# A change to a kernel

A Trainium2 kernel in Tile. Each change is traced through the code before it is run; then its result is given, and at the end why.

## The inputs

From the reference program:

~~~python
kernel_name = 'mk_conv_attn_hybrid_d4_conv_nhwc96_1f976d'
~~~

The reference program's inputs, by name, type and shape:

~~~text
x: float32 [4, 64, 64, 96]
L0_conv_in_proj_w: float32 [384, 96]
L0_conv_conv_w: float32 [192, 1, 3, 3]
L0_conv_conv_b: float32 [192]
L0_conv_x_proj_weight: float32 [4, 38, 192]
L0_conv_dt_projs_weight: float32 [4, 192, 6]
L0_conv_dt_projs_bias: float32 [4, 192]
L0_conv_A_logs: float32 [768, 16]
L0_conv_Ds: float32 [768]
L0_conv_out_norm_w: float32 [192]
L0_conv_out_norm_b: float32 [192]
L0_conv_out_proj_w: float32 [96, 192]
L1_conv_in_proj_w: float32 [768, 192]
L1_conv_conv_w: float32 [384, 1, 3, 3]
L1_conv_conv_b: float32 [384]
L1_conv_x_proj_w: float32 [4, 44, 384]
L1_conv_dt_w: float32 [4, 384, 12]
L1_conv_dt_b: float32 [4, 384]
L1_conv_A_logs: float32 [1536, 16]
L1_conv_Ds: float32 [1536]
L1_conv_out_norm_w: float32 [384]
L1_conv_out_norm_b: float32 [384]
L1_conv_out_proj_w: float32 [192, 384]
L2_attn_Wqkv: float32 [96, 288]
L2_attn_bqkv: float32 [288]
L2_attn_Wff: float32 [96, 96]
L2_attn_bff: float32 [96]
L2_ffn_W1: float32 [384, 96]
L2_ffn_b1: float32 [384]
L2_ffn_W2: float32 [96, 384]
L2_ffn_b2: float32 [96]
L3_attn_Wqkv: float32 [96, 288]
L3_attn_bqkv: float32 [288]
L3_attn_Wff: float32 [96, 96]
L3_attn_bff: float32 [96]
L3_ffn_W1: float32 [384, 96]
L3_ffn_b1: float32 [384]
L3_ffn_W2: float32 [96, 384]
L3_ffn_b2: float32 [96]
~~~

## The kernel

This version passes the check below. Parts that the changes do not touch are left out, as marked.

~~~python
from contextlib import ExitStack
import concourse.bass as bass
import concourse.tile as tile
from concourse import mybir
F32 = mybir.dt.float32
F16 = mybir.dt.float16
F8 = mybir.dt.float8e5
AF = mybir.ActivationFunctionType
ALU = mybir.AluOpType
AX = mybir.AxisListType
PSUM = bass.MemoryType.PSUM
DRAM = bass.MemoryType.DRAM
NB, HH, WW, CH = 4, 64, 64, 96
# ... lines 14 to 45 stand in the diff
        def load(name, shape):
            t = pool.tile(list(shape), F32, name=f"{cfg.pre}_{name}", tag=name)
# ... lines 48 to 112 stand in the diff
                    )
# ... lines 114 to 120 stand in the diff
                        nc.tensor.matmul(
                            pc[:, :n].rearrange("p (r w) -> p r w", w=W),
                            self.diag[:, c, t, :],
                            pad[:, r0 + dy : r0 + dy + r, dx : dx + W],
# ... lines 125 to 286 stand in the diff
                    nc.tensor.matmul(pm[:, :n], self.mean_w, yv[:, c, :], start=(c == 0), stop=(c == C - 1))
                for c in range(C):
                    nc.vector.tensor_tensor(yv[:, c, :], yv[:, c, :], pm[:, :n], ALU.subtract)
                sq = wp.tile([P, C, 512], F32, name=f"sq_{nm}", tag="sq")
                nc.scalar.activation(sq[:, :, :n], yv, AF.Square)
                pv = ps.tile([P, 512], F32, name=f"pv_{nm}", tag="pv")
                for c in range(C):
                    nc.tensor.matmul(pv[:, :n], self.mean_w, sq[:, c, :n], start=(c == 0), stop=(c == C - 1))
                rs = wp.tile([P, 512], F32, name=f"rs_{nm}", tag="rs")
                nc.scalar.activation(rs[:, :n], pv[:, :n], AF.Sqrt, bias=self.eps)
                nc.vector.reciprocal(rs[:, :n], rs[:, :n])
# ... lines 298 to 385 stand in the diff
    with ExitStack() as ctx:
        w = {k[3:]: v for k, v in ins.items() if k.startswith("l1_")}
        blk = Block(tc, ctx, cfg, w, ident, dram)
        cp = ctx.enter_context(tc.tile_pool(name="l1c", bufs=1))
        cst = {}
        for name in ("fw", "fh_re", "fh_im", "ih_re", "ih_im", "iw_re", "iw_im"):
            cst[name] = cp.tile(list(consts[name].shape), F32, name=f"c_{name}", tag=name)
            nc.sync.dma_start(out=cst[name], in_=consts[name])
        for b in range(NB):
            xin = blk.keep_tile("xin", (CH, 2, cfg.L), b)
            image = x0[b].rearrange("(h w) c -> w h c", w=WW)
            with (
                tc.tile_pool(name=f"ff{b}", bufs=1) as fp,
                tc.tile_pool(name=f"ffps{b}", bufs=2, space=PSUM) as fps,
            ):
                xw = fp.tile([WW, HH, CH], F32, name=f"xw_{b}", tag="xw")
                nc.sync.dma_start(out=xw, in_=image)
                z = fp.tile([HH, 2 * WF, CH], F32, name=f"z_{b}", tag="z")
                for c0 in range(0, CH, 6):
                    pz = fps.tile([HH, 6, 2 * WF], F32, name=f"pfz_{b}_{c0}", tag="pfz")
                    for i in range(6):
                        nc.tensor.matmul(pz[:, i, :], xw[:, :, c0 + i], cst["fw"], start=True, stop=True)
                    nc.any.tensor_copy(z[:, :, c0 : c0 + 6], pz.rearrange("p c k -> p k c"))
                for k0 in range(0, WF, 4):
                    nk = min(4, WF - k0)
                    px = fps.tile([CH, 4, 2, HH], F32, name=f"pfx_{b}_{k0}", tag="pfx")
                    for i in range(nk):
                        o = px[:, i, :, :].rearrange("p r h -> p (r h)")
                        nc.tensor.matmul(o, z[:, k0 + i, :], cst["fh_re"], start=True, stop=False)
                        nc.tensor.matmul(o, z[:, WF + k0 + i, :], cst["fh_im"], start=False, stop=True)
                    for r in range(2):
                        nc.any.tensor_copy(
# ... lines 418 to 427 stand in the diff
                    tc.tile_pool(name=f"f1ps{b}", bufs=2, space=PSUM) as ps,
# ... lines 429 to 446 stand in the diff
                                po[:, :m, :],
                            )
                        k0 += nk
                with (
                    tc.tile_pool(name=f"fi{b}", bufs=2) as ip,
                    tc.tile_pool(name=f"fips{b}", bufs=2, space=PSUM) as ips,
                ):
                    v = op.tile([WF, 2, HH, CH], F32, name=f"v_{b}", tag="v")
                    for c0 in range(0, CH, 4):
                        pv = ips.tile([WF, 4, 2, HH], F32, name=f"piv_{b}_{c0}", tag="piv")
                        for i in range(4):
                            o = pv[:, i, :, :].rearrange("p r h -> p (r h)")
                            nc.tensor.matmul(o, att[:, :, 0, c0 + i], cst["ih_re"], start=True, stop=False)
                            nc.tensor.matmul(o, att[:, :, 1, c0 + i], cst["ih_im"], start=False, stop=True)
                        for r in range(2):
                            nc.any.tensor_copy(
                                v[:, r, :, c0 : c0 + 4].rearrange("p h c -> p c h"), pv[:, :, r, :]
                            )
                    HC = 16
                    for h0 in range(0, HH, HC):
                        xr = ip.tile([WW, HC, CH], F32, name=f"xr1_{b}_{h0}", tag="xr1")
                        nc.sync.dma_start(out=xr, in_=image[:, h0 : h0 + HC, :])
                        for i0 in range(0, HC, 4):
                            po = ips.tile([WW, 4, CH], F32, name=f"pio_{b}_{h0}_{i0}", tag="pio")
# ... lines 471 to 489 left out
    nc.scalar.activation(s, s, AF.Sqrt, bias=eps, scale=1.0 / CH)
# ... lines 491 to 493 left out
def token_layers(tc, ins, consts, ident, x1, out):
    nc = tc.nc
    with ExitStack() as ctx:
        cp = ctx.enter_context(tc.tile_pool(name="tkc", bufs=1))
        eps = cp.tile([128, 1], F32, name="tk_eps", tag="eps")
# ... lines 499 to 532 left out
        wp = ctx.enter_context(tc.tile_pool(name="tkw", bufs=2))
        ps = ctx.enter_context(tc.tile_pool(name="tkps", bufs=2, space=PSUM))
        for b in range(NB):
            x = tp.tile([128, NT, CH], F32, name=f"tok_{b}", tag="tok")
            nc.sync.dma_start(out=x, in_=x1[b].rearrange("(p t) c -> p t c", t=NT))
            for ly, d in zip((2, 3), wts):
# ... lines 539 to 568 left out
                wo = wp.tile([CH + 1, CH], F32, name=f"wo_{nm}", tag="wo")
                nc.sync.dma_start(out=wo[CH : CH + 1, :], in_=d["bff"])
                nc.vector.tensor_copy(wo[:CH, :], pw)
                for g in range(NT // 4):
# ... lines 573 to 578 left out
                    po = ps.tile([128, 4, CH], F32, name=f"pao_{nm}_{g}", tag="po")
# ... lines 580 to 583 left out
                xn = layer_norm(nc, wp, x, eps, nm + "f")
                for g in range(NT // 4):
# ... lines 586 to 600 left out
                    po = ps.tile([128, 4, CH], F32, name=f"pfo_{nm}_{g}", tag="po")
# ... lines 602 to 621 left out
def build(tc, ins, consts, out):
    nc = tc.nc
    with (
        tc.tile_pool(name="const", bufs=1) as cp,
        tc.tile_pool(name="dram", bufs=1, space=DRAM) as dram,
    ):
        ident = cp.tile([128, 128], F32, name="ident", tag="ident")
        nc.sync.dma_start(out=ident, in_=consts["ident"])
        x0 = [dram.tile([LTOK, CH], F32, name=f"x0_{b}", tag=f"x0_{b}") for b in range(NB)]
# ... lines 631 to 633 left out
        token_layers(tc, ins, consts, ident, x1, out)
def _constants(np):
    n, k = np.arange(WW), np.arange(WF)
    aw = 2 * np.pi * (np.outer(n, k) % WW) / WW
    cw, sw = np.cos(aw), np.sin(aw)
    sw[:, 0] = sw[:, WF - 1] = 0.0
    ah = 2 * np.pi * (np.outer(n, n) % HH) / HH
    ch, sh = np.cos(ah), np.sin(ah)
    rw, rh = 1 / np.sqrt(WW), 1 / np.sqrt(HH)
    fold = np.where((k == 0) | (k == WF - 1), 1.0, 2.0)[:, None]
    g = np.arange(CH)
    c = {
        "ident": np.eye(128),
        "group": (g[:, None] // 3 == g[None, :] // 3) / 3.0,
        "head_mask": (g[:, None] // 16 == g[None, :] // 16) * 16**-0.5,
        "fw": np.concatenate([cw, -sw], 1) * rw,
        "fh_re": np.concatenate([ch, -sh], 1) * rh,
        "fh_im": np.concatenate([sh, ch], 1) * rh,
        "ih_re": np.concatenate([ch, sh], 1) * rh,
        "ih_im": np.concatenate([-sh, ch], 1) * rh,
        "iw_re": cw.T * fold * rw,
        "iw_im": -sw.T * fold * rw,
# ... lines 656 to 683 stand in the diff
def kernel(**inputs):
    import numpy as np
    import concourse.bacc as bacc
    from concourse.bass_utils import run_bass_kernel_spmd
    a = {k: np.asarray(v) for k, v in inputs.items()}
    data = {
        "x": a["x"].reshape(NB, LTOK, CH),
        "xT": a["x"].reshape(NB, LTOK, CH).transpose(0, 2, 1),
    }
    for cfg, pre, names in (
        (CFG0, "L0_conv_", ("x_proj_weight", "dt_projs_weight", "dt_projs_bias")),
        (CFG1, "L1_conv_", ("x_proj_w", "dt_w", "dt_b")),
    ):
        g = {k[len(pre) :]: v for k, v in a.items() if k.startswith(pre)}
        g.update({new: g[old] for new, old in zip(("x_proj", "dt_w", "dt_b"), names)})
        data.update({f"{cfg.pre}_{k}": v for k, v in _block_inputs(np, cfg, g).items()})
    for ly in (2, 3):
        at, ff = f"L{ly}_attn_", f"L{ly}_ffn_"
        data[f"l{ly}_wqkv"] = np.concatenate([a[at + "Wqkv"], a[at + "bqkv"][None]])
        data[f"l{ly}_wff"] = a[at + "Wff"]
        data[f"l{ly}_bff"] = a[at + "bff"][None]
        data[f"l{ly}_w1"] = a[ff + "W1"].T
# ... lines 706 to 709 left out
    arrays, ins, consts = {}, {}, {}
# ... lines 711 to 722 left out
~~~

## The check

Each version is built for the chip and then run in the instruction-level simulator with its race detector on. The run must end, and the outputs must be finite and agree with the reference within bounds. A version can fail by a data race, a semaphore race, a deadlock, NaN or inf, wrong values, a read of memory that it has not written, or a refusal by the build. The simulator fills memory that was never written with NaN and refuses most reads of bytes that still belong to an earlier tile. Tile gives a tile its slot at its first write; tiles of one tag take their slots in the order in which the code first writes them, while other ready work may be reordered; a deadlock over slots is found when the kernel is built.

## Change 1, to the kernel above

~~~diff
--- before.py
+++ after.py
@@ -14,32 +14,33 @@
 LTOK = HH * WW
 WF = WW // 2 + 1
 NST = 16
+C, P = 3, 128
 class Cfg:
-    def __init__(self, pre, P, C, KI, H, W, R, seg_len, sub_lens, rows, out_cols, eps):
+    def __init__(self, pre, NI, KI, H, W, R, seg_len, sub_len, rows, out_cols, eps):
         self.pre = pre
-        self.P, self.C, self.KI = P, C, KI
-        self.DI = P * C
+        self.NI, self.PI, self.KI = NI, P // NI, KI
+        self.DI = C * self.PI
         self.H, self.W, self.L = H, W, H * W
         self.R, self.M = R, R + 2 * NST
-        self.seg_len, self.sub_lens = seg_len, sub_lens
+        self.seg_len, self.sub_len = seg_len, sub_len
         self.nseg = self.L // seg_len
+        self.nsub = seg_len // sub_len
         self.rows = rows
         self.out_cols = out_cols
         self.eps = eps
-CFG0 = Cfg("l0", 96, 2, 1, HH, WW, 6, 1024, (512, 512), [8] * 8, None, 1e-5)
-CFG1 = Cfg("l1", 128, 3, 2, HH, WF, 12, 704, (384, 320), [13, 13, 13, 13, 12], (7, 7, 7, 6, 6), 1e-5)
-def columns(t, idx, cfg, wh, start, n):
-    a = t[:, idx, :]
-    if not wh:
-        return a[:, start : start + n].rearrange("p (a b) -> p a b", a=1)
-    w0, nw = start // cfg.H, n // cfg.H
-    return a.rearrange("p (h w) -> p w h", w=cfg.W)[:, w0 : w0 + nw, :]
+CFG0 = Cfg("l0", 2, 1, HH, WW, 6, 1024, 512, [8] * 8, None, 1e-5)
+CFG1 = Cfg("l1", 1, 2, HH, WF, 12, 704, 352, [13, 13, 13, 13, 12], (7, 7, 7, 6, 6), 1e-5)
+NBLK = 4
+def by_column(flat, cfg):
+    return flat.rearrange("p (h w) -> p w h", w=cfg.W)
+def by_row(flat, cfg):
+    return flat.rearrange("p (w h) -> p h w", h=cfg.H)
 def shaped(flat, like):
     return flat.rearrange("p (a b) -> p a b", a=like.shape[1])
 class Block:
     def __init__(self, tc, ctx, cfg, w, ident, dram):
         self.tc, self.nc, self.cfg, self.dram = tc, tc.nc, cfg, dram
-        nc, P, C = tc.nc, cfg.P, cfg.C
+        nc = tc.nc
         pool = ctx.enter_context(tc.tile_pool(name=cfg.pre + "w", bufs=1))
         self.keep = ctx.enter_context(tc.tile_pool(name=cfg.pre + "keep", bufs=1))
         self.ident = ident
@@ -48,65 +49,74 @@
             nc.sync.dma_start(out=t, in_=w[name])
             return t
         self.inw = load("inw", (CH, cfg.KI, 2 * cfg.DI))
-        self.xpw = load("xpw", (P, C, 2, 2 * cfg.M))
-        self.dtw = load("dtw", (cfg.R, 4, cfg.DI))
+        self.xpw = load("xpw", (P, C, 4, cfg.NI * cfg.M))
+        self.dtw = load("dtw", (cfg.NI * cfg.R, 4, C * P))
         self.dtb = load("dtb", (P, C, 4))
         self.conv_b = load("conv_b", (P, C))
         self.lnw = load("lnw", (P, C))
         self.lnb = load("lnb", (P, C))
         self.wo = load("wo", (P, C, w["wo"].shape[2]))
+        self.mean_w = load("mean_w", (P, P))
         convw = load("conv_w", (P, C, 9))
         alog = load("alog", (P, C, 4, NST))
         ds = load("ds", (P, C, 4))
         self.A = pool.tile([P, C, 4, NST], F32, name=cfg.pre + "_A", tag="A")
         nc.scalar.activation(self.A, alog, AF.Exp)
         nc.vector.tensor_scalar(self.A, self.A, -1.0, None, ALU.mult)
-        self.dsum = pool.tile([P, C], F32, name=cfg.pre + "_dsum", tag="dsum")
-        nc.vector.tensor_reduce(self.dsum, ds, AX.X, ALU.add)
+        dsum = pool.tile([P, C], F32, name=cfg.pre + "_dsum", tag="dsum")
+        nc.vector.tensor_reduce(dsum, ds, AX.X, ALU.add)
+        self.skip = pool.tile([P, C, P], F32, name=cfg.pre + "_skip", tag="skip")
         self.diag = pool.tile([P, C, 9, P], F32, name=cfg.pre + "_diag", tag="diag")
         for c in range(C):
+            nc.vector.tensor_scalar(self.skip[:, c, :], ident, dsum[:, c : c + 1], None, ALU.mult)
             for t in range(9):
                 nc.vector.tensor_scalar(
-                    self.diag[:, c, t, :], ident[:P, :P], convw[:, c, t : t + 1], None, ALU.mult
+                    self.diag[:, c, t, :], ident, convw[:, c, t : t + 1], None, ALU.mult
                 )
-        self.mean_w = pool.tile([P, P], F32, name=cfg.pre + "_meanw", tag="meanw")
-        nc.vector.memset(self.mean_w, 1.0 / cfg.DI)
         self.eps = pool.tile([P, 1], F32, name=cfg.pre + "_eps", tag="eps")
         nc.vector.memset(self.eps, cfg.eps)
-    def keep_tile(self, name, shape, b):
-        return self.keep.tile(list(shape), F32, name=f"{self.cfg.pre}_{name}_{b}", tag=name)
-    def project(self, b, xin):
+    def keep_tile(self, name, shape, g):
+        return self.keep.tile(list(shape), F32, name=f"{self.cfg.pre}_{name}_{g}", tag=name)
+    def dram_tile(self, name, shape, g):
+        pre = self.cfg.pre
+        return self.dram.tile(list(shape), F32, name=f"{pre}_{name}_{g}", tag=f"{pre}{name}")
+    def in_proj(self, out, half, c, xin, views):
+        nc, cfg = self.nc, self.cfg
+        col = half * cfg.DI + c * cfg.PI
+        for i in range(cfg.NI):
+            for ki in range(cfg.KI):
+                rhs = views(xin[i][:, ki, :])
+                o = out[i * cfg.PI : (i + 1) * cfg.PI, :]
+                nc.tensor.matmul(
+                    o if len(rhs.shape) == 2 else shaped(o, rhs),
+                    self.inw[:, ki, col : col + cfg.PI],
+                    rhs,
+                    start=(ki == 0),
+                    stop=(ki == cfg.KI - 1),
+                )
+    def project(self, g, xin):
         nc, tc, cfg = self.nc, self.tc, self.cfg
-        P, C, H, W = cfg.P, cfg.C, cfg.H, cfg.W
-        u = self.keep_tile("u", (P, C, cfg.L), b)
-        nmax = max(cfg.rows) * W
-        xd = [
-            self.dram.tile([2 * cfg.M, cfg.L], F32, name=f"{cfg.pre}_xd_{b}_{j}", tag=f"{cfg.pre}xd{j}")
-            for j in range(2)
-        ]
+        H, W, L, M, NI = cfg.H, cfg.W, cfg.L, cfg.M, cfg.NI
+        us = [self.dram_tile(f"u{j}", (P, C, L), g) for j in range(2)]
+        xd = [self.dram_tile(f"xd{k}", (NI, M, L), g) for k in range(4)]
         with (
-            tc.tile_pool(name=f"{cfg.pre}pad{b}", bufs=2) as padp,
-            tc.tile_pool(name=f"{cfg.pre}pj{b}", bufs=3) as stp,
-            tc.tile_pool(name=f"{cfg.pre}pjps{b}", bufs=2, space=PSUM) as ps,
+            tc.tile_pool(name=f"{cfg.pre}pad{g}", bufs=2) as padp,
+            tc.tile_pool(name=f"{cfg.pre}pju{g}", bufs=1) as up,
+            tc.tile_pool(name=f"{cfg.pre}pj{g}", bufs=2) as stp,
+            tc.tile_pool(name=f"{cfg.pre}pjps{g}", bufs=2, space=PSUM) as ps,
         ):
+            u = up.tile([P, C, L], F32, name=f"{cfg.pre}_uu_{g}", tag="uu")
             for c in range(C):
-                pad = padp.tile([P, H + 2, W + 2], F32, name=f"pad_{b}_{c}", tag="pad")
+                pad = padp.tile([P, H + 2, W + 2], F32, name=f"pad_{g}_{c}", tag="pad")
                 nc.gpsimd.memset(pad[:, 0, :], 0.0)
                 nc.gpsimd.memset(pad[:, H + 1, :], 0.0)
                 nc.gpsimd.memset(pad[:, 1 : H + 1, 0:1], 0.0)
                 nc.gpsimd.memset(pad[:, 1 : H + 1, W + 1 : W + 2], 0.0)
                 r0 = 0
                 for r in cfg.rows:
-                    pi = ps.tile([P, 512], F32, name=f"pi_{b}_{c}_{r0}", tag="pi")
+                    pi = ps.tile([P, 512], F32, name=f"pi_{g}_{c}_{r0}", tag="pi")
                     n = r * W
-                    for ki in range(cfg.KI):
-                        nc.tensor.matmul(
-                            pi[:, :n],
-                            self.inw[:, ki, c * P : (c + 1) * P],
-                            xin[:, ki, r0 * W : r0 * W + n],
-                            start=(ki == 0),
-                            stop=(ki == cfg.KI - 1),
-                        )
+                    self.in_proj(pi[:, :n], 0, c, xin, lambda t: t[:, r0 * W : r0 * W + n])
                     nc.vector.tensor_copy(
                         pad[:, 1 + r0 : 1 + r0 + r, 1 : 1 + W],
                         pi[:, :n].rearrange("p (r w) -> p r w", w=W),
@@ -114,7 +124,7 @@
                     r0 += r
                 r0 = 0
                 for r in cfg.rows:
-                    pc = ps.tile([P, 512], F32, name=f"pc_{b}_{c}_{r0}", tag="pc")
+                    pc = ps.tile([P, 512], F32, name=f"pc_{g}_{c}_{r0}", tag="pc")
                     n = r * W
                     for t in range(9):
                         dy, dx = divmod(t, 3)
@@ -125,162 +135,187 @@
                             start=(t == 0),
                             stop=(t == 8),
                         )
-                    last = nc.scalar.activation(
+                    nc.scalar.activation(
                         u[:, c, r0 * W : r0 * W + n], pc[:, :n], AF.Silu, bias=self.conv_b[:, c : c + 1]
                     )
                     r0 += r
-            with tc.issue_after(last.ins):
-                nc.scalar.preload_act_table_set("natural_log_exp_and_others")
+                nc.sync.dma_start(out=us[0][:, c, :], in_=u[:, c, :])
+            per = 2 if 2 * NI * M <= P else 1
+            n, S = cfg.sub_len, cfg.seg_len
             for j in range(2):
                 for s in range(cfg.nseg):
-                    stage = stp.tile([2 * cfg.M, cfg.seg_len], F32, name=f"xds_{b}_{j}_{s}", tag="xds")
-                    off = 0
-                    for n in cfg.sub_lens:
-                        px = ps.tile([2 * cfg.M, 512], F32, name=f"px_{b}_{j}_{s}_{off}", tag="px")
+                    seg = slice(s * S, (s + 1) * S)
+                    v = u[:, :, seg]
+                    if j == 1:
+                        v = stp.tile([P, C, S], F32, name=f"{cfg.pre}_ut_{g}_{s}", tag="ut")
                         for c in range(C):
-                            rhs = columns(u, c, cfg, j == 1, s * cfg.seg_len + off, n)
-                            nc.tensor.matmul(
-                                shaped(px[:, :n], rhs),
-                                self.xpw[:, c, j, :],
-                                rhs,
-                                start=(c == 0),
-                                stop=(c == C - 1),
+                            nc.gpsimd.tensor_copy(
+                                v[:, c, :].rearrange("p (w h) -> p w h", h=H),
+                                by_column(u[:, c, :], cfg)[:, s * S // H : (s + 1) * S // H, :],
                             )
-                        nc.vector.tensor_copy(stage[:, off : off + n], px[:, :n])
-                        off += n
-                    nc.sync.dma_start(
-                        out=xd[j][:, s * cfg.seg_len : (s + 1) * cfg.seg_len], in_=stage
-                    )
-        return u, xd
-    def scan(self, b, u, xd):
+                        nc.sync.dma_start(out=us[1][:, :, seg], in_=v)
+                    for k0 in range(0, 2, per):
+                        dirs = [j + 2 * (k0 + i) for i in range(per)]
+                        stage = stp.tile([per * NI * M, S], F32, name=f"xds_{g}_{j}_{k0}_{s}", tag="xds")
+                        for i in range(cfg.nsub):
+                            px = ps.tile([per * NI * M, 512], F32, name=f"px_{g}_{j}_{k0}_{s}_{i}", tag="px")
+                            for c in range(C):
+                                nc.tensor.matmul(
+                                    px[:, :n],
+                                    self.xpw[:, c, 2 * j + k0 : 2 * j + k0 + per, :].rearrange("p k m -> p (k m)"),
+                                    v[:, c, i * n : (i + 1) * n],
+                                    start=(c == 0),
+                                    stop=(c == C - 1),
+                                )
+                            nc.vector.tensor_copy(stage[:, i * n : (i + 1) * n], px[:, :n])
+                        for q, k in enumerate(dirs):
+                            nc.sync.dma_start(
+                                out=xd[k][:, :, seg].rearrange("i m l -> (i m) l"),
+                                in_=stage[q * NI * M : (q + 1) * NI * M, :],
+                            )
+        return us, xd
+    def scan(self, g, us, xd):
         nc, tc, cfg = self.nc, self.tc, self.cfg
-        P, C, S, R, M = cfg.P, cfg.C, cfg.seg_len, cfg.R, cfg.M
-        NG = 2
-        y = self.keep_tile("y", (P, C, cfg.L), b)
+        S, R, M, NI, PI = cfg.seg_len, cfg.R, cfg.M, cfg.NI, cfg.PI
+        n_sub, sub = cfg.nsub, cfg.sub_len
+        ys = [self.dram_tile(f"y{j}", (P, C, cfg.L), g) for j in range(2)]
         with (
-            tc.tile_pool(name=f"{cfg.pre}sd{b}", bufs=2) as dp,
-            tc.tile_pool(name=f"{cfg.pre}st{b}", bufs=1) as stp,
-            tc.tile_pool(name=f"{cfg.pre}sw{b}", bufs=4) as wp,
-            tc.tile_pool(name=f"{cfg.pre}sps{b}", bufs=1, space=PSUM) as ps,
+            tc.tile_pool(name=f"{cfg.pre}sd{g}", bufs=4) as dp,
+            tc.tile_pool(name=f"{cfg.pre}sb{g}", bufs=3) as bp,
+            tc.tile_pool(name=f"{cfg.pre}sy{g}", bufs=5) as yp,
+            tc.tile_pool(name=f"{cfg.pre}st{g}", bufs=2) as stp,
+            tc.tile_pool(name=f"{cfg.pre}sw{g}", bufs=3) as wp,
+            tc.tile_pool(name=f"{cfg.pre}sps{g}", bufs=2, space=PSUM) as ps,
         ):
             items = []
             for k in (0, 2, 1, 3):
                 order = range(cfg.nseg - 1, -1, -1) if k >= 2 else range(cfg.nseg)
                 items += [(k, s, i == 0, i == cfg.nseg - 1) for i, s in enumerate(order)]
-            def prepare(k, s):
-                wh, row, c0 = k % 2 == 1, (k // 2) * M, s * S
-                nm = f"{b}_{k}_{s}"
-                dts = dp.tile([R, S], F32, name=f"dts_{nm}", tag="dts")
-                nc.sync.dma_start(out=dts, in_=xd[k % 2][row : row + R, c0 : c0 + S])
-                got = []
-                for c in range(C):
-                    pd = ps.tile([P, 2, 512], F32, name=f"pd_{nm}_{c}", tag="pd", bufs=(8 - 2 * C) // 2)
-                    d = dp.tile([P, S], F32, name=f"delta_{nm}_{c}", tag=f"delta{c}")
-                    x = dp.tile([P, S], F32, name=f"du_{nm}_{c}", tag=f"du{c}")
-                    e = dp.tile([P, S], F32, name=f"e_{nm}_{c}", tag="e", bufs=1)
-                    bias = self.dtb[:, c, k : k + 1]
-                    off = 0
-                    for i, n in enumerate(cfg.sub_lens):
-                        p = pd[:, i, :n]
-                        nc.tensor.matmul(
-                            p,
-                            self.dtw[:, k, c * P : (c + 1) * P],
-                            dts[:, off : off + n],
-                            start=True,
-                            stop=True,
+            def subs(t):
+                return t.rearrange("p (b l) -> p b l", b=n_sub) if len(t.shape) == 2 else t[:, :, :sub]
+            def prepare(k, s, c):
+                c0 = s * S
+                nm = f"{g}_{k}_{s}_{c}"
+                if c == 0:
+                    self.dts = dp.tile([NI * R, S], F32, name=f"dts_{nm}", tag="dts", bufs=2)
+                    for i in range(NI):
+                        nc.sync.dma_start(
+                            out=self.dts[i * R : (i + 1) * R, :], in_=xd[k][i, 0:R, c0 : c0 + S]
                         )
-                        nc.scalar.activation(e[:, off : off + n], p, AF.Abs, bias=bias)
-                        nc.scalar.activation(d[:, off : off + n], p, AF.Relu, bias=bias)
-                        off += n
-                    nc.scalar.activation(e, e, AF.Exp, scale=-1.0)
-                    nc.vector.tensor_scalar(x, e, 1.0, 1.0, ALU.add, ALU.subtract)
-                    nc.gpsimd.tensor_tensor(x, e, x, ALU.subtract)
-                    nc.scalar.activation(e, e, AF.Ln, bias=1.0)
-                    nc.gpsimd.tensor_tensor(e, e, x, ALU.add)
-                    nc.gpsimd.tensor_tensor(d, d, e, ALU.add)
-                    uu = columns(u, c, cfg, wh, c0, S)
-                    nc.gpsimd.tensor_tensor(shaped(x, uu), shaped(d, uu), uu, ALU.mult)
-                    got.append((d, x))
-                return got
-            ready = prepare(*items[0][:2])
+                uu = dp.tile([P, S], F32, name=f"us_{nm}", tag="us", bufs=2)
+                nc.sync.dma_start(out=uu, in_=us[k % 2][:, c, c0 : c0 + S])
+                y = yp.tile([P, S], F32, name=f"y_{nm}", tag="y")
+                if k >= 2:
+                    nc.sync.dma_start(out=y, in_=ys[k % 2][:, c, c0 : c0 + S])
+                pd = ps.tile([P, n_sub, 512], F32, name=f"pd_{nm}", tag="pd", bufs=1)
+                for i in range(n_sub):
+                    nc.tensor.matmul(
+                        pd[:, i, :sub],
+                        self.dtw[:, k, c * P : (c + 1) * P],
+                        self.dts[:, i * sub : (i + 1) * sub],
+                        start=True,
+                        stop=True,
+                    )
+                d = dp.tile([P, S], F32, name=f"delta_{nm}", tag="delta")
+                nc.scalar.activation(subs(d), subs(pd), AF.Exp, bias=self.dtb[:, c, k : k + 1])
+                nc.scalar.activation(d, d, AF.Ln, bias=1.0)
+                x = dp.tile([P, S], F32, name=f"du_{nm}", tag="du")
+                nc.vector.tensor_tensor(x, d, uu, ALU.mult)
+                return d, x, uu, y
+            def broadcast(k, s, n, what):
+                t = bp.tile([P, 2, S], F32, name=f"bc{what}_{g}_{k}_{s}_{n}", tag=f"bc{what}")
+                r0 = R + what * NST + n
+                for i in range(NI):
+                    nc.sync.dma_start(
+                        out=t[i * PI : (i + 1) * PI],
+                        in_=xd[k][i : i + 1, r0 : r0 + 2, s * S : (s + 1) * S].to_broadcast([PI, 2, S]),
+                    )
+                return t
+            def finish(job):
+                h, cc, acc, first, stop, y, store = job
+                o = wp.tile([P, S], F32, name=f"hc_{store[0]}", tag="hc")
+                nc.vector.tensor_tensor(o, h, cc, ALU.mult)
+                for i in range(n_sub):
+                    nc.tensor.matmul(
+                        acc[:, i, :sub], self.ident, o[:, i * sub : (i + 1) * sub], start=first, stop=stop
+                    )
+                if stop:
+                    nc.scalar.copy(subs(y), subs(acc))
+                    if store[1] is not None:
+                        nc.sync.dma_start(out=store[1], in_=y)
+            ready = {c: prepare(*items[0][:2], c) for c in range(C)}
+            state, job = None, None
             for it, (k, s, first, last) in enumerate(items):
-                wh, rev, row, c0 = k % 2 == 1, k >= 2, (k // 2) * M, s * S
+                rev = k >= 2
                 step = -1 if rev else 1
-                nm = f"{b}_{k}_{s}"
+                now, ready = ready, {}
                 if first:
                     state = [
-                        stp.tile([P, NST], F32, name=f"state_{b}_{k}_{c}", tag=f"state{c}") for c in range(C)
+                        stp.tile([P, NST], F32, name=f"state_{g}_{k}_{c}", tag=f"state{c}") for c in range(C)
                     ]
-                now = ready
-                acc = [ps.tile([P, 2, 512], F32, name=f"acc_{nm}_{c}", tag=f"acc{c}") for c in range(C)]
-                for n in range(NST):
-                    if n == NST // 2 and it + 1 < len(items):
-                        ready = prepare(*items[it + 1][:2])
-                    if n % NG == 0:
-                        bc = []
-                        for what in range(2):
-                            t = dp.tile([P, NG, S], F32, name=f"bc{what}_{nm}_{n}", tag=f"bc{what}")
-                            r0 = row + R + what * NST + n
-                            nc.sync.dma_start(
-                                out=t,
-                                in_=xd[k % 2][r0 : r0 + NG, c0 : c0 + S]
-                                .rearrange("(o n) l -> o n l", o=1)
-                                .to_broadcast([P, NG, S]),
+                for n0 in range(0, NST, NBLK):
+                    end = n0 + NBLK == NST
+                    bcs = [[broadcast(k, s, n, w) for w in range(2)] for n in range(n0, n0 + NBLK, 2)]
+                    for c in range(C):
+                        delta, du, uu, y = now[c]
+                        acc = ps.tile([P, n_sub, 512], F32, name=f"acc_{g}_{k}_{s}_{n0}_{c}", tag="acc", bufs=1)
+                        opened = n0 > 0 or k != 1
+                        for n in range(n0, n0 + NBLK):
+                            nm = f"{g}_{k}_{s}_{n}_{c}"
+                            b, cc = (t[:, n % 2, :] for t in bcs[(n - n0) // 2])
+                            a = ps.tile([P, S], F32, name=f"a_{nm}", tag="a")
+                            h = wp.tile([P, S], F32, name=f"h_{nm}", tag="h")
+                            st = state[c][:, n : n + 1]
+                            nc.scalar.activation(a, delta, AF.Exp, scale=self.A[:, c, k, n : n + 1])
+                            nc.gpsimd.tensor_tensor(h, du, b, ALU.mult)
+                            nc.vector.tensor_tensor_scan(
+                                h[:, ::step],
+                                a[:, ::step],
+                                h[:, ::step],
+                                0.0 if first else st,
+                                ALU.mult,
+                                ALU.add,
                             )
-                            bc.append(t)
-                    for c in range(C):
-                        delta, du = now[c]
-                        da = wp.tile([P, S], F32, name=f"da_{nm}_{n}_{c}", tag="da")
-                        h = wp.tile([P, S], F32, name=f"h_{nm}_{n}_{c}", tag="h")
-                        st = state[c][:, n : n + 1]
-                        nc.scalar.activation(da, delta, AF.Exp, scale=self.A[:, c, k, n : n + 1])
-                        nc.gpsimd.tensor_tensor(h, du, bc[0][:, n % NG, :], ALU.mult)
-                        nc.vector.tensor_tensor_scan(
-                            h[:, ::step],
-                            da[:, ::step],
-                            h[:, ::step],
-                            0.0 if first else st,
-                            ALU.mult,
-                            ALU.add,
-                        )
-                        if not last:
-                            nc.scalar.copy(st, h[:, 0:1] if rev else h[:, S - 1 : S])
-                        nc.vector.tensor_tensor(da, h, bc[1][:, n % NG, :], ALU.mult)
-                        off = 0
-                        for i, m in enumerate(cfg.sub_lens):
-                            nc.tensor.matmul(
-                                acc[c][:, i, :m],
-                                self.ident[:P, :P],
-                                da[:, off : off + m],
-                                start=(n == 0),
-                                stop=(n == NST - 1),
-                            )
-                            off += m
-                for c in range(C):
-                    off = 0
-                    for i, m in enumerate(cfg.sub_lens):
-                        yy = columns(y, c, cfg, wh, c0 + off, m)
-                        a = shaped(acc[c][:, i, :m], yy)
-                        if k == 0:
-                            uu = columns(u, c, cfg, wh, c0 + off, m)
-                            nc.vector.scalar_tensor_tensor(
-                                yy, uu, self.dsum[:, c : c + 1], a, ALU.mult, ALU.add
-                            )
-                        else:
-                            nc.vector.tensor_tensor(yy, yy, a, ALU.add)
-                        off += m
+                            if not last:
+                                nc.scalar.copy(st, h[:, 0:1] if rev else h[:, S - 1 : S])
+                            if job:
+                                finish(job)
+                            if n == n0 and opened:
+                                add = (self.skip[:, c, :], uu) if n0 == 0 and k == 0 else (self.ident, y)
+                                for i in range(n_sub):
+                                    nc.tensor.matmul(
+                                        acc[:, i, :sub], add[0], add[1][:, i * sub : (i + 1) * sub],
+                                        start=True, stop=False,
+                                    )
+                            stop = n == n0 + NBLK - 1
+                            to = ys[k % 2][:, c, s * S : (s + 1) * S] if end and stop else None
+                            job = (h, cc, acc, n == n0 and not opened, stop, y, (nm, to))
+                        if end and it + 1 < len(items):
+                            ready[c] = prepare(*items[it + 1][:2], c)
+            finish(job)
+        return ys
+    def merge(self, g, ys, pool):
+        nc, tc, cfg = self.nc, self.tc, self.cfg
+        y = pool.tile([P, C, cfg.L], F32, name=f"{cfg.pre}_y_{g}", tag="y")
+        with tc.tile_pool(name=f"{cfg.pre}mg{g}", bufs=2) as mp:
+            for c in range(C):
+                t = mp.tile([P, cfg.L], F32, name=f"{cfg.pre}_yc_{g}_{c}", tag="yc")
+                nc.sync.dma_start(out=y[:, c, :], in_=ys[0][:, c, :])
+                nc.sync.dma_start(out=t, in_=ys[1][:, c, :])
+                v = y[:, c, :].rearrange("p (h w) -> p h w", w=cfg.W)
+                eng = nc.gpsimd if c == C - 1 else nc.vector
+                eng.tensor_tensor(v, v, by_row(t, cfg), ALU.add)
         return y
-    def normalize(self, b, y):
+    def normalize(self, g, y):
         nc, tc, cfg = self.nc, self.tc, self.cfg
-        P, C = cfg.P, cfg.C
         with (
-            tc.tile_pool(name=f"{cfg.pre}ln{b}", bufs=2) as wp,
-            tc.tile_pool(name=f"{cfg.pre}lnps{b}", bufs=2, space=PSUM) as ps,
+            tc.tile_pool(name=f"{cfg.pre}ln{g}", bufs=2) as wp,
+            tc.tile_pool(name=f"{cfg.pre}lnps{g}", bufs=2, space=PSUM) as ps,
         ):
             start = 0
             for r in cfg.rows:
                 n = r * cfg.W
-                nm = f"{cfg.pre}_{b}_{start}"
+                nm = f"{cfg.pre}_{g}_{start}"
                 yv = y[:, :, start : start + n]
                 pm = ps.tile([P, 512], F32, name=f"pm_{nm}", tag="pm")
                 for c in range(C):
@@ -298,88 +333,100 @@
                 for c in range(C):
                     nc.gpsimd.tensor_tensor(yv[:, c, :], yv[:, c, :], rs[:, :n], ALU.mult)
                 start += n
-    def gate(self, wp, ps, b, xin, y, start, n, wh):
+    def gate(self, wp, ps, g, xin, y, start, n, wh):
         nc, cfg = self.nc, self.cfg
-        P, C = cfg.P, cfg.C
-        nm = f"{cfg.pre}_{b}_{start}"
+        nm = f"{cfg.pre}_{g}_{start}"
+        def view(t):
+            if not wh:
+                return t[:, start : start + n]
+            w0, nw = start // cfg.H, n // cfg.H
+            return by_column(t, cfg)[:, w0 : w0 + nw, :]
         t = wp.tile([P, C, 512], F32, name=f"gt_{nm}", tag="gt")
-        g = wp.tile([P, C, 512], F32, name=f"gz_{nm}", tag="gz")
+        gz = wp.tile([P, C, 512], F32, name=f"gz_{nm}", tag="gz")
         for c in range(C):
             pz = ps.tile([P, 512], F32, name=f"pz_{nm}_{c}", tag="pz")
-            for ki in range(cfg.KI):
-                rhs = columns(xin, ki, cfg, wh, start, n)
-                nc.tensor.matmul(
-                    shaped(pz[:, :n], rhs),
-                    self.inw[:, ki, cfg.DI + c * P : cfg.DI + (c + 1) * P],
-                    rhs,
-                    start=(ki == 0),
-                    stop=(ki == cfg.KI - 1),
-                )
-            nc.scalar.activation(g[:, c, :n], pz[:, :n], AF.Silu)
-            yv = columns(y, c, cfg, wh, start, n)
-            nc.vector.tensor_scalar(
-                shaped(t[:, c, :n], yv), yv, self.lnw[:, c : c + 1], self.lnb[:, c : c + 1], ALU.mult, ALU.add
-            )
-            nc.gpsimd.tensor_tensor(t[:, c, :n], t[:, c, :n], g[:, c, :n], ALU.mult)
+            self.in_proj(pz[:, :n], 1, c, xin, view)
+            nc.scalar.activation(gz[:, c, :n], pz[:, :n], AF.Silu)
+            yv = view(y[:, c, :])
+            o = t[:, c, :n] if len(yv.shape) == 2 else shaped(t[:, c, :n], yv)
+            nc.vector.tensor_scalar(o, yv, self.lnw[:, c : c + 1], self.lnb[:, c : c + 1], ALU.mult, ALU.add)
+            nc.gpsimd.tensor_tensor(t[:, c, :n], t[:, c, :n], gz[:, c, :n], ALU.mult)
         return t
 def layer0(tc, ins, consts, ident, dram, x0):
     nc = tc.nc
     cfg = CFG0
+    PI = cfg.PI
     with ExitStack() as ctx:
         w = {k[3:]: v for k, v in ins.items() if k.startswith("l0_")}
         blk = Block(tc, ctx, cfg, w, ident, dram)
         cp = ctx.enter_context(tc.tile_pool(name="l0c", bufs=1))
         grp = cp.tile([CH, CH], F32, name="grp", tag="grp")
         nc.sync.dma_start(out=grp, in_=consts["group"])
-        for b in range(NB):
-            xn = blk.keep_tile("xin", (CH, 1, LTOK), b)
-            nc.sync.dma_start(out=xn[:, 0, :], in_=ins["xT"][b])
+        for g in range(NB // cfg.NI):
+            stats = []
+            for i in range(cfg.NI):
+                gm = cp.tile([CH, 1], F32, name=f"gm_{g}_{i}", tag=f"gm{g}{i}")
+                rs = cp.tile([CH, 1], F32, name=f"grs_{g}_{i}", tag=f"grs{g}{i}")
+                stats.append((gm, rs))
+            def load(pool, i, first):
+                b = g * cfg.NI + i
+                xn = pool.tile([CH, 1, LTOK], F32, name=f"l0_xin_{b}_{first}", tag=f"xin{i}")
+                nc.sync.dma_start(out=xn[:, 0, :], in_=ins["xT"][b])
+                gm, rs = stats[i]
+                if first:
+                    with (
+                        tc.tile_pool(name=f"gn{b}", bufs=1) as gp,
+                        tc.tile_pool(name=f"gnps{b}", bufs=1, space=PSUM) as gps,
+                    ):
+                        st = gp.tile([CH, 8, 6], F32, name=f"gst_{b}", tag="gst")
+                        for q in range(8):
+                            nc.vector.bn_stats(st[:, q, :], xn[:, 0, q * 512 : (q + 1) * 512])
+                        mv = gp.tile([CH, 2], F32, name=f"gmv_{b}", tag="gmv")
+                        nc.vector.bn_aggr(mv, st.rearrange("p a b -> p (a b)"))
+                        pg = gps.tile([CH, 1], F32, name=f"pg_{b}", tag="pg")
+                        nc.tensor.matmul(pg, grp, mv[:, 0:1], start=True, stop=True)
+                        nc.vector.tensor_copy(gm, pg)
+                        dv = gp.tile([CH, 1], F32, name=f"gdv_{b}", tag="gdv")
+                        nc.vector.tensor_tensor(dv, mv[:, 0:1], gm, ALU.subtract)
+                        nc.vector.scalar_tensor_tensor(dv, dv, dv, mv[:, 1:2], ALU.mult, ALU.add)
+                        pv = gps.tile([CH, 1], F32, name=f"pgv_{b}", tag="pgv")
+                        nc.tensor.matmul(pv, grp, dv, start=True, stop=True)
+                        nc.scalar.activation(rs, pv, AF.Sqrt, bias=blk.eps[:CH])
+                        nc.vector.reciprocal(rs, rs)
+                nc.vector.tensor_scalar(xn[:, 0, :], xn[:, 0, :], gm, rs, ALU.subtract, ALU.mult)
+                return xn
+            with tc.tile_pool(name=f"l0x{g}", bufs=1) as xp:
+                us, xd = blk.project(g, [load(xp, i, True) for i in range(cfg.NI)])
+            ys = blk.scan(g, us, xd)
             with (
-                tc.tile_pool(name=f"gn{b}", bufs=1) as gp,
-                tc.tile_pool(name=f"gnps{b}", bufs=1, space=PSUM) as gps,
+                tc.tile_pool(name=f"l0y{g}", bufs=1) as yp,
+                tc.tile_pool(name=f"l0z{g}", bufs=1) as xp,
+                tc.tile_pool(name=f"f0{g}", bufs=2) as wp,
+                tc.tile_pool(name=f"f0ps{g}", bufs=2, space=PSUM) as ps,
             ):
-                st = gp.tile([CH, 8, 6], F32, name=f"gst_{b}", tag="gst")
-                for i in range(8):
-                    nc.vector.bn_stats(st[:, i, :], xn[:, 0, i * 512 : (i + 1) * 512])
-                mv = gp.tile([CH, 2], F32, name=f"gmv_{b}", tag="gmv")
-                nc.vector.bn_aggr(mv, st.rearrange("p a b -> p (a b)"))
-                pg = gps.tile([CH, 1], F32, name=f"pg_{b}", tag="pg")
-                nc.tensor.matmul(pg, grp, mv[:, 0:1], start=True, stop=True)
-                gm = gp.tile([CH, 1], F32, name=f"gm_{b}", tag="gm")
-                nc.vector.tensor_copy(gm, pg)
-                dv = gp.tile([CH, 1], F32, name=f"gdv_{b}", tag="gdv")
-                nc.vector.tensor_tensor(dv, mv[:, 0:1], gm, ALU.subtract)
-                nc.vector.scalar_tensor_tensor(dv, dv, dv, mv[:, 1:2], ALU.mult, ALU.add)
-                pv = gps.tile([CH, 1], F32, name=f"pgv_{b}", tag="pgv")
-                nc.tensor.matmul(pv, grp, dv, start=True, stop=True)
-                rs = gp.tile([CH, 1], F32, name=f"grs_{b}", tag="grs")
-                nc.scalar.activation(rs, pv, AF.Sqrt, bias=blk.eps)
-                nc.vector.reciprocal(rs, rs)
-                nc.vector.tensor_scalar(xn[:, 0, :], xn[:, 0, :], gm, rs, ALU.subtract, ALU.mult)
-            u, xd = blk.project(b, xn)
-            y = blk.scan(b, u, xd)
-            blk.normalize(b, y)
-            with (
-                tc.tile_pool(name=f"f0{b}", bufs=2) as wp,
-                tc.tile_pool(name=f"f0ps{b}", bufs=2, space=PSUM) as ps,
-            ):
-                for i in range(LTOK // 512):
-                    xr = wp.tile([128, 4, CH], F32, name=f"xr_{b}_{i}", tag="xr")
-                    tok = slice(i * 512, (i + 1) * 512)
-                    nc.sync.dma_start(out=xr, in_=ins["x"][b, tok, :].rearrange("(t p) c -> p t c", p=128))
-                    t = blk.gate(wp, ps, b, xn, y, i * 512, 512, False)
-                    po = ps.tile([128, 4, CH], F32, name=f"po_{b}_{i}", tag="po")
-                    for q in range(4):
-                        for c in range(cfg.C):
-                            nc.tensor.matmul(
-                                po[:, q, :],
-                                t[:, c, q * 128 : (q + 1) * 128],
-                                blk.wo[:, c, :],
-                                start=(c == 0),
-                                stop=(c == cfg.C - 1),
-                            )
-                    nc.vector.tensor_tensor(xr, xr, po, ALU.add)
-                    nc.sync.dma_start(out=x0[b][tok, :].rearrange("(t p) c -> p t c", p=128), in_=xr)
+                y = blk.merge(g, ys, yp)
+                blk.normalize(g, y)
+                xin = [load(xp, i, False) for i in range(cfg.NI)]
+                for q in range(LTOK // 512):
+                    tok = slice(q * 512, (q + 1) * 512)
+                    t = blk.gate(wp, ps, g, xin, y, q * 512, 512, False)
+                    for i in range(cfg.NI):
+                        b = g * cfg.NI + i
+                        half = slice(i * PI, (i + 1) * PI)
+                        xr = wp.tile([128, 4, CH], F32, name=f"xr_{b}_{q}", tag="xr")
+                        nc.sync.dma_start(out=xr, in_=ins["x"][b, tok, :].rearrange("(t p) c -> p t c", p=128))
+                        po = ps.tile([128, 4, CH], F32, name=f"po_{b}_{q}", tag="po")
+                        for m in range(4):
+                            for c in range(C):
+                                nc.tensor.matmul(
+                                    po[:, m, :],
+                                    t[half, c, m * 128 : (m + 1) * 128],
+                                    blk.wo[half, c, :],
+                                    start=(c == 0),
+                                    stop=(c == C - 1),
+                                )
+                        nc.vector.tensor_tensor(xr, xr, po, ALU.add)
+                        nc.sync.dma_start(out=x0[b][tok, :].rearrange("(t p) c -> p t c", p=128), in_=xr)
 def layer1(tc, ins, consts, ident, dram, x0, x1):
     nc = tc.nc
     cfg = CFG1
@@ -418,10 +465,14 @@
                             xin[:, r, :].rearrange("p (h w) -> p w h", w=WF)[:, k0 : k0 + nk, :],
                             px[:, :nk, r, :],
                         )
-            u, xd = blk.project(b, xin)
-            y = blk.scan(b, u, xd)
-            blk.normalize(b, y)
-            with tc.tile_pool(name=f"fo{b}", bufs=1) as op:
+            us, xd = blk.project(b, [xin])
+            ys = blk.scan(b, us, xd)
+            with (
+                tc.tile_pool(name=f"l1y{b}", bufs=1) as yp,
+                tc.tile_pool(name=f"fo{b}", bufs=1) as op,
+            ):
+                y = blk.merge(b, ys, yp)
+                blk.normalize(b, y)
                 att = op.tile([HH, WF, 2, CH], F32, name=f"att_{b}", tag="att")
                 with (
                     tc.tile_pool(name=f"f1{b}", bufs=2) as wp,
@@ -429,18 +480,18 @@
                 ):
                     k0 = 0
                     for nk in cfg.out_cols:
-                        t = blk.gate(wp, ps, b, xin, y, k0 * HH, nk * HH, True)
+                        t = blk.gate(wp, ps, b, [xin], y, k0 * HH, nk * HH, True)
                         for i0 in range(0, nk, 2):
                             m = min(2, nk - i0)
                             po = ps.tile([HH, 2, 2 * CH], F32, name=f"po1_{b}_{k0}_{i0}", tag="po")
                             for i in range(m):
-                                for c in range(cfg.C):
+                                for c in range(C):
                                     nc.tensor.matmul(
                                         po[:, i, :],
                                         t[:, c, (i0 + i) * HH : (i0 + i + 1) * HH],
                                         blk.wo[:, c, :],
                                         start=(c == 0),
-                                        stop=(c == cfg.C - 1),
+                                        stop=(c == C - 1),
                                     )
                             nc.any.tensor_copy(
                                 att[:, k0 + i0 : k0 + i0 + m, :, :].rearrange("p k r c -> p k (r c)"),
@@ -656,28 +707,37 @@
     }
     return {k: np.ascontiguousarray(v, np.float32) for k, v in c.items()}
 def _block_inputs(np, cfg, g):
-    P, C = cfg.P, cfg.C
+    NI, PI, M, R = cfg.NI, cfg.PI, cfg.M, cfg.R
     def chan(v):
-        return v.reshape(C, P).T
+        v = v.reshape((C, PI) + v.shape[1:])
+        v = v.transpose((1, 0) + tuple(range(2, v.ndim)))
+        return np.concatenate([v] * NI)
     def dirs(v):
-        v = v.reshape((4, C, P) + v.shape[1:])
-        return v.transpose((2, 1, 0) + tuple(range(3, v.ndim)))
+        v = v.reshape((4, cfg.DI) + v.shape[1:])
+        return chan(v.transpose((1, 0) + tuple(range(2, v.ndim))))
     inw = g["in_proj_w"].reshape(2 * cfg.DI, CH, cfg.KI).transpose(1, 2, 0)
-    xp = g["x_proj"]
-    xp = np.stack([np.concatenate([xp[0], xp[2]]), np.concatenate([xp[1], xp[3]])])
+    xp = np.zeros((P, C, 4, NI, M), np.float32)
+    dt = np.zeros((NI, R, 4, C, P), np.float32)
+    mean = np.zeros((P, P), np.float32)
+    for i in range(NI):
+        half = slice(i * PI, (i + 1) * PI)
+        xp[half, :, :, i] = g["x_proj"].reshape(4, M, C, PI).transpose(3, 2, 0, 1)
+        dt[i, :, :, :, half] = g["dt_w"].reshape(4, C, PI, R).transpose(3, 0, 1, 2)
+        mean[half, half] = 1.0 / cfg.DI
     wo = g["out_proj_w"]
     if cfg.KI == 2:
         wo = wo.reshape(CH, 2, cfg.DI).transpose(1, 0, 2).reshape(2 * CH, cfg.DI)
     return {
         "inw": inw,
-        "xpw": xp.reshape(2, 2 * cfg.M, C, P).transpose(3, 2, 0, 1),
-        "dtw": g["dt_w"].transpose(2, 0, 1),
+        "xpw": xp[:, :, [0, 2, 1, 3]].reshape(P, C, 4, NI * M),
+        "dtw": dt.reshape(NI * R, 4, C * P),
         "dtb": dirs(g["dt_b"].reshape(-1)),
-        "conv_w": g["conv_w"].reshape(C, P, 9).transpose(1, 0, 2),
+        "conv_w": chan(g["conv_w"].reshape(cfg.DI, 9)),
         "conv_b": chan(g["conv_b"]),
         "lnw": chan(g["out_norm_w"]),
         "lnb": chan(g["out_norm_b"]),
-        "wo": wo.T.reshape(C, P, -1).transpose(1, 0, 2),
+        "wo": chan(wo.T),
+        "mean_w": mean,
         "alog": dirs(g["A_logs"]),
         "ds": dirs(g["Ds"]),
     }
~~~

### Trace

1. Hunks in order.
 - Config: `C, P = 3, 128`. CFG0 packs NI=2 images with PI=64; CFG1 has NI=1. Sub-lengths are 512 and 352.
 - Block: `xpw`, `dtw`, `mean_w` loaded in new shapes; new `skip`; DRAM tiles `u`, `xd`, `y`.
 - `in_proj`/`project`: two partition halves into `pi`; `u` and its transpose `ut` go to DRAM; `px`, `stage`.
 - `scan`: pools dp, bp, yp, stp, wp, ps; `prepare`, `broadcast`, `finish`; deferred `job`; blocks of NBLK=4.
 - `merge`, `normalize`, `gate`, `layer0`, `layer1`: reload of `ys`, halves of `wo`.
 - `_block_inputs`: new host layouts.

2. Host shapes. In layer 0, M=6+32=38, so `xpw` is [128,3,4,76] and `dtw` is [12,4,384]. `xp[half, :, :, i]` is (64,3,4,38), which `reshape(4, M, C, PI).transpose(3, 2, 0, 1)` supplies. The order `[0, 2, 1, 3]` puts direction j+2q at index 2j+q, and `dirs = [j + 2 * (k0 + i) ...]` names the same one. Layer 0 has 2·2·38=152 > 128, so per=1; layer 1 has 88, so per=2. The layouts match.

3. `in_proj`. Do the two groups for i=0 and i=1 clear each other's bits in one bank? The outputs are partitions 0:64 and 64:128, which are different quadrants. The Trainium skill's PSUM page makes the clearing per bank × written quadrants, so they are independent. In the output projection, `t[half, ...]` and `blk.wo[half, ...]` both start at 0 or both at 64: legal row positions.

4. PSUM in `scan`. `pd` is 2·512·4=4096 bytes, 2 banks, bufs=1. `acc` is 2 banks, bufs=1. `a` is 4096 bytes (2816 in layer 1, padded to 2 banks), bufs=2, so 4 banks. The total is 8 of 8. The scan instruction reads `a` from PSUM and `h` from SBUF: only one PSUM tensor. GpSimd gets `du`, `b`, `h`, all SBUF.

5. SBUF in `scan`, layer 0, per partition: dts 8, us 8, delta 16, du 16, bc 48, y 20, h and hc 24 KiB, about 140 KiB. The weights, mostly `diag` at 13.5 KiB and `dtw` at 6, add roughly 30. This is far below 208 KiB. `project` takes 32 (xin) + 34 (pad) + 48 (u) + 32 (ut, xds), also fitting with the weights.

6. Does tag `us`, bufs=2, deadlock? For k=0 three `uu` tiles are prepared, and each is read again by the skip matmul at n0=0. The load of uu(c=2) needs uu(c=0) released. The last read of uu(c=0) in code order is a TensorE matmul needing only `self.skip`, `uu` and a free `acc`. It does not depend on uu(c=2). Later, `acc` is freed by the prior item's `finish`, which does not need the new uu either. No cycle follows from the printed dependencies.

7. Tag `acc`, bufs=1. At n=n0 of a new c, `if job: finish(job)` copies the old acc out before the opening matmul writes the new one. For k=1, n0=0 there is no opening matmul, and the first product has start=True. At n0=4 the opening matmul reads `y`, but that same c's n=3 job was closed two channels before, so `y` is written. At c=0, k=0, n0=4 the value is likewise present. Each bank has one start and one stop.

8. Tag `y`, bufs=5. Three current tiles are live, and `ready[0]` makes four; when c=1 ends, y(c=0) is already being stored and one more slot exists. Later requests need only stores already named in code. It fits.

9. DRAM result path: for k>=2, who writes the bytes `prepare` loads? It issues `nc.sync.dma_start(out=y, in_=ys[k % 2][:, c, c0 : c0 + S])`. The only writer of `ys` is `finish`: `nc.sync.dma_start(out=store[1], in_=y)`. With nseg=4, `items` runs (0,0),(0,1),(0,2),(0,3), then (2,3),(2,2),(2,1),(2,0). The change of direction keeps segment 3.

10. Run item (0,3), n0=12, c=0, g=0. At n=12 the former job is finished; n=13 finishes the job of 12, n=14 that of 13, n=15 that of 14. At n=15 `stop` is true, `to = ys[0][:, 0, 3072:4096]`, and `job` is only set. The loop over n ends. Then `if end and it + 1 < len(items): ready[c] = prepare(*items[it + 1][:2], c)` runs as prepare(2, 3, 0). It loads `ys[0][:, 0, 3072:4096]`.

11. Is the store traced before that load? No: `finish(job)` for n=15 is next called inside c=1, n=12. The load therefore comes first in program order, and tracked dependencies can only make the later store wait for it (write after read). c=1 repeats this. For c=2 the pending job is finished in item (2,3), c=0, again after prepare(2, 3, 2). So on every schedule the three loads read segment 3 of `y0` before anything wrote it.

12. Were those bytes written otherwise? Earlier items stored segments 0 to 2 only, and g=0 is the first tile of that DRAM tag. The bytes are unwritten, hence NaN. That `y` goes into the opening matmul of k=2 as `(self.ident, y)` and spreads to the accumulator. Segments 2, 1, 0 of k=2 are safe, since their stores were closed long before. The same flaw recurs at (1,3)→(3,3), and in layer 1 with nseg=3 at segment 2.

13. Remaining places. `merge` runs after the final `finish(job)`, so its loads are behind the stores. `by_row` on 4096 elements gives h by w, matching `v`. The reloaded xin uses kept `gm`, `rs`. `mean_w` is block diagonal, so the images do not mix. No further fault appears.

14. Weighing: space, banks and slots close. The load at the turn from k=0 to k=2 precedes its only writer on every schedule and in the first group. The forecast is a read of never-written DRAM, which would otherwise show as NaN downstream; the read itself is met first.

Verdict before the run: it reads memory that it has not written, or goes out of bounds (chance of passing: 5 in 100).

### Result

The version produced NaN or inf.

~~~text
NonfiniteError: l0_y0_0_829 has 131072 nan elements, 100%
~~~

## Trying a fix

Steps 10 to 12 found it: `l0_y0_0` is `ys[0]` of g=0, and 131072 = 128·1024 is one load by `prepare(2, 3, c)`. The pending job must be finished before `prepare` wherever the next item keeps its segment, which also mends the turn (1,3)→(3,3) and layer 1.

~~~diff
--- before.py
+++ after.py
@@ -292,4 +292,7 @@
                             job = (h, cc, acc, n == n0 and not opened, stop, y, (nm, to))
                         if end and it + 1 < len(items):
+                            if items[it + 1][1] == s:
+                                finish(job)
+                                job = None
                             ready[c] = prepare(*items[it + 1][:2], c)
             finish(job)
~~~

At a turn the store of segment s for channel c is now traced before the load of the same bytes, so the load waits for it. `if job:` skips the emptied job, and the last item still leaves one for the closing `finish(job)`. No tile is added; `acc`, `h` and `y` are released earlier in program order, and the skip matmul's `uu` is not involved at a turn. The remaining risk is wrong values that the NaN hid. Chance of passing: 88 in 100.

The patched version passed the check.

The passing run bears out the cause: at the turns (0,3) to (2,3) and (1,3) to (3,3), and in layer 1 at segment 2, the pending store is now traced before the load. It was not run on a chip. The patch cures the fault; at those turns the job is no longer deferred past `prepare`. One wording is too wide: the job "must be finished before `prepare` wherever the next item keeps its segment". From (2,0) to (1,0) the segment stays too, but `if k >= 2` skips the load, so that flush was not needed.

## Why change 1 failed

The rule that decides the case comes from the code and from Tile's tracking in program order: a load traced before the store gets no wait on it; only the reverse order makes the load wait. Before the change `y` was one SBUF tile from `keep_tile`, written at k=0 and updated in place at the end of each item, and `prepare` did not touch it.

A chip would be harmed too: the code puts the load first there as well, so leftover DRAM contents enter the sum (not run).

The trace in hindsight. The cause was reached in steps 9 to 12, decided by steps 10 and 11, which hold. Step 14 and the verdict named the wrong kind of result: they set the unwritten read ahead of a NaN, but the check reported that very read as NaN, since memory never written is filled with NaN. Recounted: `scan` uses 2 + 2 + 4 = 8 banks; in layer 0 its SBUF tiles, without the small `state` tiles, add to 8 + 8 + 16 + 16 + 48 + 20 + 24 = 140 KiB. The checker reported NaN at the DRAM tile itself, so the spread into the accumulator in step 12 was not shown. The failing version was built and reached the simulator, and a deadlock over slots is found at the build, which settles the slot doubts of steps 6 to 8; the patched version passed with the same tiles and `bufs`. The trace named no second kind of fault, and the pass shows none hidden behind the NaN.

To carry over. When a change defers stores and also prefetches for a later item, check for every prefetch whether it reads bytes whose store is still pending in code order; here that happens where the direction changes.
